# A change to a kernel

A Trainium2 kernel in Tile for eight cores. Each change is traced through the code before it is run; then its result is given, and at the end why.

## The inputs

From the reference program:

~~~python
kernel_name = 'mk_macaron_d1_jaxref_r4_98a085'
_drawn_inputs = setup_float32
def setup_float32(seed: int=0):
    np.random.seed(seed)
    _w = jnp.asarray
    def _L0_attn_setup():
        import jax, jax.numpy as jnp
        import numpy as np
        B, T = (4, 512)
        D_MODEL = 256
        N_HEADS = 8
        HEAD_DIM = 64
        KV_LRANK = 64
        def _orthogonalize_per_head(w):
            chunks = w.reshape(N_HEADS, HEAD_DIM, D_MODEL)
            def ns(m):
                A = m @ m.T
                Bm = 1.5 * jnp.eye(HEAD_DIM, dtype=m.dtype) - 0.5 * A
                return Bm @ m
            return jax.vmap(ns)(chunks).reshape(w.shape)
        key = jax.random.key(0)
        ks = jax.random.split(key, 6)
        def lin(k, out_dim, in_dim):
            bound = 1.0 / np.sqrt(in_dim)
            return jax.random.uniform(k, (out_dim, in_dim), jnp.float32, -bound, bound)
        Wq = _orthogonalize_per_head(lin(ks[0], N_HEADS * HEAD_DIM, D_MODEL))
        return {'x': jax.random.normal(ks[1], (B, T, D_MODEL), jnp.float32), 'Wq': Wq, 'Wkv_down': lin(ks[2], KV_LRANK, D_MODEL), 'Wk_up': lin(ks[3], N_HEADS * HEAD_DIM, KV_LRANK), 'Wv_up': lin(ks[4], N_HEADS * HEAD_DIM, KV_LRANK), 'Wo': lin(ks[5], D_MODEL, N_HEADS * HEAD_DIM)}
    _L0_attn_in = _L0_attn_setup()
    def _L0_ffn_setup():
        import jax, jax.numpy as jnp
        import numpy as np
        B, S, H, I, E = (2, 1024, 256, 128, 8)
        key = jax.random.key(0)
        ks = jax.random.split(key, 5)
        scale_h = 1.0 / np.sqrt(H)
        scale_i = 1.0 / np.sqrt(I)
        return {'hidden_states': jax.random.normal(ks[0], (B, S, H), dtype=jnp.float32), 'gate_w': jax.random.normal(ks[1], (E, H), dtype=jnp.float32) * scale_h, 'w_gate': jax.random.normal(ks[2], (E, I, H), dtype=jnp.float32) * scale_h, 'w_up': jax.random.normal(ks[3], (E, I, H), dtype=jnp.float32) * scale_h, 'w_down': jax.random.normal(ks[4], (E, H, I), dtype=jnp.float32) * scale_i}
    _L0_ffn_in = _L0_ffn_setup()
    _d = {'L0_attn_x': _L0_attn_in['x'], 'L0_attn_Wq': _L0_attn_in['Wq'], 'L0_attn_Wkv_down': _L0_attn_in['Wkv_down'], 'L0_attn_Wk_up': _L0_attn_in['Wk_up'], 'L0_attn_Wv_up': _L0_attn_in['Wv_up'], 'L0_attn_Wo': _L0_attn_in['Wo'], 'L0_ffn_gate_w': _L0_ffn_in['gate_w'], 'L0_ffn_w_gate': _L0_ffn_in['w_gate'], 'L0_ffn_w_up': _L0_ffn_in['w_up'], 'L0_ffn_w_down': _L0_ffn_in['w_down']}
    _x0 = _d['L0_attn_x']
    _d['L0_attn_x'] = jax.random.normal(jax.random.fold_in(jax.random.key(0), 1), (4, 1024, 256), dtype=_x0.dtype)
    del _x0
    return _d
def setup_float32(seed=0):
    import zlib
    import numpy as np
    out = dict(_drawn_inputs(seed))
    spreads = {}
    factors = {'L0_attn_Wq': 3.989,
     'L0_attn_Wkv_down': 4.05,
     'L0_attn_Wk_up': 3.821,
     'L0_attn_Wv_up': 3.5,
     'L0_attn_Wo': 3.448}
    for name, (base, spread) in spreads.items():
        noise = np.random.default_rng([zlib.crc32(name.encode()), seed]).standard_normal(out[name].shape)
        drawn = base * np.exp(spread * noise) if base else spread * noise
        out[name] = jnp.asarray(drawn.astype(out[name].dtype))
    for name, factor in factors.items():
        out[name] = (out[name] * factor).astype(out[name].dtype)
    return out
def setup_inputs():
    return {k: jnp.asarray(v).astype(jnp.bfloat16) for k, v in setup_float32(0).items()}
~~~

## The kernel

This version passes the check below.

~~~python
import contextlib
import concourse.bass as bass
import concourse.tile as tile
from concourse import mybir
from concourse.libnrt import PhysicalAddress, get_dma_mask_from_physical, logical_to_physical_core_id
from concourse.masks import make_identity
F32 = mybir.dt.float32
BF = mybir.dt.bfloat16
HF = mybir.dt.float16
ALU = mybir.AluOpType
ACT = mybir.ActivationFunctionType
AX = mybir.AxisListType
ENG = mybir.EngineType
T = 4
D = 256
E = 8
SHIFT = 60.0
def _core(arm, rank):
    logical = arm.logical - arm.logical % 8 + rank
    phys = logical_to_physical_core_id(logical, arm.node_id_4)
    pa = PhysicalAddress.from_phys(phys, node_id=arm.node_id_4)
    return pa, get_dma_mask_from_physical(arm.pa.phys, phys)
def kernel(tc, ins, outs):
    nc = tc.nc
    v, s, g, pe = nc.vector, nc.scalar, nc.gpsimd, nc.tensor
    out = outs[0]
    x_d = ins["L0_attn_x"][:, :, :].flatten_outer_dims()
    with contextlib.ExitStack() as st:
        const = st.enter_context(tc.tile_pool(name="const", bufs=1))
        work = st.enter_context(tc.tile_pool(name="work", bufs=2))
        ps = st.enter_context(tc.tile_pool(name="ps", bufs=2, space=bass.MemoryType.PSUM))
        def bank(tag, name, shape, dt=F32):
            return ps.tile(list(shape), dt, name=name, tag=tag, bufs={"S": 3, "gut": 2}.get(tag, 1))
        x_sb = const.tile([128, T, D], BF, name="x_sb")
        x_v = x_d.rearrange("(p t) d -> p t d", t=T)
        wg_sb = const.tile([128, E, D], BF, name="wg_sb")
        wu_sb = const.tile([128, E, D], BF, name="wu_sb")
        gw_sb = const.tile([8, D], BF, name="gw_sb")
        wg_v = ins["L0_ffn_w_gate"][:, :, :].rearrange("e i d -> i e d")
        wu_v = ins["L0_ffn_w_up"][:, :, :].rearrange("e i d -> i e d")
        nc.sync.dma_start(out=x_sb[:, 0:2], in_=x_v[:, 0:2])
        nc.scalar.dma_start(out=x_sb[:, 2:4], in_=x_v[:, 2:4])
        nc.sync.dma_start(out=gw_sb[:], in_=ins["L0_ffn_gate_w"][:, :])
        nc.scalar.dma_start(out=wu_sb[:, 0:4], in_=wu_v[:, 0:4])
        nc.sync.dma_start(out=wg_sb[:, 0:4], in_=wg_v[:, 0:4])
        nc.scalar.dma_start(out=wu_sb[:, 4:8], in_=wu_v[:, 4:8])
        nc.sync.dma_start(out=wg_sb[:, 4:8], in_=wg_v[:, 4:8])
        wd_sb = const.tile([128, E, 2, 128], BF, name="wd_sb")
        nc.sync.dma_start(out=wd_sb[:], in_=ins["L0_ffn_w_down"][:, :, :].rearrange("e (h a) i -> h e a i", a=2))
        wkv_sb = const.tile([64, D], BF, name="wkv_sb")
        nc.sync.dma_start(out=wkv_sb[:], in_=ins["L0_attn_Wkv_down"][:, :])
        wq_sb = const.tile([128, 4, D], BF, name="wq_sb")
        nc.sync.dma_start(out=wq_sb[:], in_=ins["L0_attn_Wq"][:, :].rearrange("(j o) d -> o j d", o=128))
        warm = const.tile([128, 512], HF, name="warm")
        v.memset(warm[:], 1.0)
        idh = const.tile([128, 128], HF, name="idh")
        idb = const.tile([128, 128], BF, name="idb")
        make_identity(nc, idh[:])
        make_identity(nc, idb[:])
        mhalf = const.tile([128, T], F32, name="mhalf")
        g.memset(mhalf[:], -0.5)
        em8 = const.tile([128, E], F32, name="em8")
        g.iota(em8[:], pattern=[[1, E]], base=-E, channel_multiplier=0, allow_small_or_imprecise_dtypes=True)
        ones_h = warm[:, 0:128]
        bias_c = const.tile([128, 1], F32, name="bias_c")
        g.memset(bias_c[:], -SHIFT)
        wk_bd = const.tile([128, 4, 128], BF, name="wk_bd")
        wv_bd = const.tile([128, 4, 128], BF, name="wv_bd")
        g.memset(wk_bd[:], 0.0)
        g.memset(wv_bd[:], 0.0)
        for w_bd, nm in ((wk_bd, "L0_attn_Wk_up"), (wv_bd, "L0_attn_Wv_up")):
            src = ins[nm][:, :].rearrange("(j two o) r -> two o j r", two=2, o=64)
            for a in range(2):
                nc.sync.dma_start(out=w_bd[a * 64:(a + 1) * 64, :, a * 64:(a + 1) * 64], in_=src[a])
        wo_sb = const.tile([128, 2, 512], BF, name="wo_sb")
        nc.sync.dma_start(out=wo_sb[:], in_=ins["L0_attn_Wo"][:, :].rearrange("(a m) o -> m a o", a=2))
        CW = 256 + 2 * 66
        mine = const.tile([128, 2, CW], HF, name="mine")
        peer = const.tile([128, 2, CW], HF, name="peer")
        def latT(kv, kt):
            return kv[:, kt // 2, (kt % 2) * 128:(kt % 2 + 1) * 128]
        def ltok(kv, kt):
            o = 256 + (kt % 2) * 66
            return kv[:, kt // 2, o:o + 65]
        def ltoks(c):
            return mine[:, c, 256:].rearrange("p (t r) -> p t r", t=2)
        for c in range(2):
            g.memset(ltoks(c)[:, :, 64:66], 1.0)
        gath = const.tile([128, 8, T, D], BF, name="gath")
        osb = const.tile([128, T, D], BF, name="osb")
        cctx = tc.collective(replica_groups=[list(range(8))], shared_outs=[peer[:], gath[:]], sems=5)
        cc = st.enter_context(cctx)
        s.preload_act_table(ACT.Silu)
        pw = bank("S", "pw", [128, 512])
        for _ in range(9):
            pe.matmul(pw[:], lhsT=ones_h, rhs=warm[:], start=True, stop=True)
        def layernorm(src, n, nm, tag="misc", ev=None):
            stats = work.tile([128, n, 6], F32, name="stats" + nm)
            mv = work.tile([128, n, 2], F32, name="mv" + nm)
            vpe = work.tile([128, n], F32, name="vpe" + nm)
            rstd = work.tile([128, n], F32, name="rstd" + nm)
            xn = work.tile([128, n, D], HF, name="xn" + nm)
            for t in range(n):
                v.bn_stats(stats[:, t, :], src(t))
            for t in range(n):
                v.bn_aggr(mv[:, t, :], stats[:, t, :])
            v.tensor_scalar_add(vpe[:], mv[:, :, 1], 1e-5)
            g.tensor_tensor(out=rstd[:], in0=vpe[:], in1=mhalf[:, :n], op=ALU.pow)
            for t in range(n):
                v.tensor_scalar(out=xn[:, t, :], in0=src(t), scalar1=mv[:, t, 0:1], scalar2=rstd[:, t:t + 1],
                                op0=ALU.subtract, op1=ALU.mult)
            pt = bank(tag, "pt_x", [128, 2, n, 128], HF)
            for t in range(n):
                for c in range(2):
                    last = pe.transpose(pt[:, c, t, :], xn[:, t, c * 128:(c + 1) * 128], idh[:])
            xnT = work.tile([128, 2, n, 128], HF, name="xnT" + nm)
            (ev or v.tensor_copy)(xnT[:], pt[:])
            return xn, xnT, last
        def route(xn, xnT, n, nm, tag="misc", out=None):
            pl = bank(tag, "pl", [128, n, E])
            for t in range(n):
                for c in range(2):
                    pe.matmul(pl[:, t, :], lhsT=xnT[:, c, t, :], rhs=gwT[:, c, :], start=(c == 0), stop=(c == 1))
            mx = work.tile([128, n], F32, name="mx" + nm)
            v.tensor_reduce(out=mx[:], in_=pl[:], axis=AX.X, op=ALU.max)
            th = work.tile([128, n], F32, name="th" + nm)
            with tc.high_priority():
                s.activation(th[:], mx[:], ACT.Tanh, scale=0.5)
            eq = work.tile([128, n, E], F32, name="eq" + nm)
            v.tensor_tensor(out=eq[:], in0=pl[:], in1=mx[:].unsqueeze(2).to_broadcast([128, n, E]), op=ALU.is_equal)
            v.tensor_tensor(out=eq[:], in0=eq[:], in1=em8[:].unsqueeze(1).to_broadcast([128, n, E]), op=ALU.mult)
            rw = work.tile([128, n], F32, name="rw" + nm)
            v.tensor_scalar(out=rw[:], in0=th[:], scalar1=0.5, scalar2=0.5, op0=ALU.mult, op1=ALU.add)
            drw = work.tile([128, n, 128], HF, name="drw" + nm)
            for t in range(n):
                v.tensor_scalar_mul(drw[:, t, :], idh[:], rw[:, t:t + 1])
            px = bank(tag, "px", [128, 2, n, 128])
            for c in range(2):
                for t in range(n):
                    pe.matmul(px[:, c, t, :], lhsT=xn[:, t, c * 128:(c + 1) * 128], rhs=drw[:, t, :], start=True, stop=True)
            xsT = out[0] if out else work.tile([128, 2, n * 128], HF, name="xsT" + nm)
            v.tensor_copy(xsT if out else xsT[:], px[:].rearrange("p c t q -> p c (t q)"))
            sel = work.tile([128, n], F32, name="sel" + nm)
            v.tensor_reduce(out=sel[:], in_=eq[:], axis=AX.X, op=ALU.min)
            dsel = work.tile([128, n, 128], HF, name="dsel" + nm)
            for t in range(n):
                v.tensor_scalar_mul(dsel[:, t, :], idh[:], sel[:, t:t + 1])
            psel = bank(tag, "psel", [128, n * 128])
            pe.matmul(psel[:], lhsT=ones_h, rhs=dsel[:].rearrange("p t q -> p (t q)"), start=True, stop=True)
            selb = out[1] if out else work.tile([128, n * 128], BF, name="selb" + nm)
            with tc.high_priority():
                s.copy(selb if out else selb[:], psel[:])
            return xsT, selb
        def gate_up(pg, pu, e, xsT):
            for w, p in ((wgT, pg), (wuT, pu)):
                for c in range(2):
                    pe.matmul(p, lhsT=w[:, c, e, :], rhs=xsT[:, c, :], start=(c == 0), stop=(c == 1))
        class Experts:
            def __init__(self, xsT, selb, n, m, nm, tag, mul, silu=False):
                self.xsT, self.selb, self.n, self.m, self.nm, self.tag, self.mul, self.silu = xsT, selb, n, m, nm, tag, mul, silu
                self.steps = E // m
                self.h = {}
            def act(self, i):
                n, m, q, nm = self.n, self.m, self.n * 128, self.nm
                gu = bank(self.tag, "gu", [128, 2, m * q])
                for k in range(m):
                    gate_up(gu[:, 0, k * q:(k + 1) * q], gu[:, 1, k * q:(k + 1) * q], i * m + k, self.xsT)
                th = work.tile([128, m * q], BF, name="th" + nm)
                with tc.high_priority():
                    self.last = s.activation(th[:], gu[:, 0, :], ACT.Silu if self.silu else ACT.Tanh,
                                             scale=1.0 if self.silu else 0.5)
                um = work.tile([128, m, q], BF, name="um" + nm)
                for k in range(m):
                    v.scalar_tensor_tensor(out=um[:, k, :], in0=self.selb, scalar=float(i * m + k - E),
                                           in1=gu[:, 1, k * q:(k + 1) * q], op0=ALU.is_equal, op1=ALU.mult)
                ga = th
                if not self.silu:
                    ga = work.tile([128, m * q], BF, name="ga" + nm)
                    v.scalar_tensor_tensor(out=ga[:], in0=th[:], scalar=1.0, in1=gu[:, 0, :], op0=ALU.add, op1=ALU.mult)
                self.h[i] = h = work.tile([128, m * q], BF, name="h" + nm, bufs=3)
                eng = self.mul[i] if isinstance(self.mul, (list, tuple)) else self.mul
                eng.tensor_tensor(out=h[:], in0=um[:].rearrange("p i q -> p (i q)"), in1=ga[:], op=ALU.mult)
            def down(self, i):
                n, m, q = self.n, self.m, self.n * 128
                if i == 0:
                    self.py = bank("py", "py", [128, n, D])
                for k in range(m):
                    for t in range(n):
                        pe.matmul(self.py[:, t, :], lhsT=self.h[i][:, k * q + t * 128:k * q + (t + 1) * 128],
                                  rhs=wdT[:, i * m + k].rearrange("p a m -> p (a m)"),
                                  start=(i == 0 and k == 0 and t == 0), stop=(i == self.steps - 1 and k == m - 1),
                                  skip_group_check=True)
            def run(self, lo=0, hi=None):
                for i in range(lo, self.steps if hi is None else hi):
                    self.act(i)
                    if i:
                        self.down(i - 1)
                if hi is None:
                    self.down(self.steps - 1)
        def ffn_out(py, dst, src, n, k=0.25):
            for t in range(n):
                v.scalar_tensor_tensor(out=dst(t).rearrange("p (m a) -> p a m", a=2),
                                       in0=py[:, t, :].rearrange("p (a m) -> p a m", a=2), scalar=k,
                                       in1=src(t).rearrange("p (m a) -> p a m", a=2), op0=ALU.mult, op1=ALU.add)
        def tiles(buf, t0):
            return lambda t: buf[:, t0 + t, :]
        gwT = const.tile([128, 2, E], BF, name="gwT")
        pt = bank("gut", "pt_gw", [128, 2, E], BF)
        for c in range(2):
            pe.transpose(pt[:, c, :], gw_sb[:, c * 128:(c + 1) * 128], idb[:8, :8])
        s.copy(gwT[:], pt[:])
        wgT = const.tile([128, 2, E, 128], BF, name="wgT")
        wuT = const.tile([128, 2, E, 128], BF, name="wuT")
        wdT = const.tile([128, E, 2, 128], BF, name="wdT")
        def gu_weights(half):
            for dst, srct in ((wuT, wu_sb), (wgT, wg_sb)):
                pt = bank("S", "pt_w", [128, 2, 4, 128], BF)
                for e in range(4):
                    for c in range(2):
                        pe.transpose(pt[:, c, e, :], srct[:, 4 * half + e, c * 128:(c + 1) * 128], idb[:])
                for c in range(2):
                    s.copy(dst[:, c, 4 * half:4 * half + 4, :], pt[:, c])
        def d_weights(half):
            pt = bank("pc", "pt_wd", [128, 4, 2, 128], BF)
            for e in range(4):
                for a in range(2):
                    pe.transpose(pt[:, e, a, :], wd_sb[:, half * 4 + e, a, :], idb[:])
            (s.copy, v.tensor_copy)[half](wdT[:, half * 4:half * 4 + 4], pt[:])
        r1 = []
        xn, xnT, last_t = layernorm(tiles(x_sb, 0), 2, "a")
        r1.append(route(xn, xnT, 2, "a"))
        with tc.issue_after(last_t.ins):
            gu_weights(0)
        xn, xnT, _ = layernorm(tiles(x_sb, 2), 2, "a", "gut")
        r1.append(route(xn, xnT, 2, "a", "gut"))
        with tc.issue_after(last_t.ins):
            gu_weights(1)
            d_weights(0)
            d_weights(1)
        x1 = const.tile([128, T, D], F32, name="x1")
        qbd = const.tile([128, T, 4, 2, 128], HF, name="qbd")
        def project(c):
            ev = (s.copy, v.tensor_copy)[c]
            hn, hT, _ = layernorm(tiles(x1, 2 * c), 2, "a", "misc", ev)
            hTf = hT[:].rearrange("p c t q -> p c (t q)")
            pk = bank("gut", "pk", [128, 256])
            for cc2 in range(2):
                pe.matmul(pk[:], lhsT=wkvT[:, cc2].rearrange("p a r -> p (a r)"), rhs=hTf[:, cc2, :],
                          start=(cc2 == 0), stop=(cc2 == 1))
            ev(mine[:, c, 0:256], pk[:])
            pkt = bank("gut", "pkt", [128, 2, 64])
            for t in range(2):
                for cc2 in range(2):
                    pe.matmul(pkt[:, t, :], lhsT=hT[:, cc2, t, :], rhs=wkvT[:, cc2, 0, :], start=(cc2 == 0), stop=(cc2 == 1))
            ev(ltoks(c)[:, :, 0:64], pkt[:])
            for jj in range(2):
                pq = bank("gut", "pq", [128, 2, 2, 128])
                for i in range(2):
                    for cc2 in range(2):
                        pe.matmul(pq[:, i].rearrange("p t q -> p (t q)"), lhsT=m_sb[:, cc2, 2 * jj + i, :], rhs=hTf[:, cc2, :],
                                  start=(cc2 == 0), stop=(cc2 == 1))
                for a in range(2):
                    (s.copy, v.tensor_copy)[a](
                        qbd[a * 64:(a + 1) * 64, 2 * c:2 * c + 2, 2 * jj:2 * jj + 2, a, :].rearrange("p t i q -> p i t q"),
                        pq[a * 64:(a + 1) * 64])
        for a in range(2):
            v.memset(qbd[(1 - a) * 64:(2 - a) * 64, :, :, a, :], 0.0)
        wkvT = const.tile([128, 2, 2, 64], HF, name="wkvT")
        m_sb = const.tile([128, 2, 4, 128], HF, name="m_sb")
        fa = Experts(r1[0][0], r1[0][1][:], 2, 1, "e1", "S", g, True)
        fb = Experts(r1[1][0], r1[1][1][:], 2, 1, "e1", "S", (g,) * 6 + (v, v), True)
        fa.run()
        ffn_out(fa.py, tiles(x1, 0), tiles(x_sb, 0), 2, 0.5)
        pt = bank("gut", "pt_kv", [128, 2, 64], BF)
        for c in range(2):
            pe.transpose(pt[:, c, :], wkv_sb[:, c * 128:(c + 1) * 128], idb[:64, :64])
        for a in range(2):
            s.copy(wkvT[:, :, a, :], pt[:])
        for c in range(2):
            pm = bank("gut", "pm", [128, 4, 128])
            for j in range(4):
                pe.matmul(pm[:, j, :], lhsT=wq_sb[:, j, c * 128:(c + 1) * 128], rhs=wk_bd[:, j, :], start=True, stop=True)
            s.mul(m_sb[:, c], pm[:], 0.125)
        project(0)
        fb.run(0, 6)
        def send(i, c):
            for arm in tc.SwitchCoreId([ENG.Pool]):
                pa, mask = _core(arm, (arm.logical % 8) ^ 1)
                cc.remote_dma(peer[:, c], mine[:, c], remote_sem=cc.sems[i], pid=pa.pnc, routing_id=pa.rid,
                              dma_engine_mask=mask)
        ctxn = const.tile([128, T, 4, 128], HF, name="ctxn")
        recs = const.tile([128, T, 2, 2, 2], F32, name="recs")
        x2 = const.tile([128, T, D], F32, name="x2")
        class Group:
            def __init__(self, t, kv, combos):
                self.t, self.kv, self.combos = t, kv, combos
                sc = bank("S", "sc", [128, 2, 256])
                for i, (j, kt) in enumerate(combos):
                    pe.matmul(sc[:, i, :], lhsT=latT(kv, kt), rhs=qbd[:, t, j].rearrange("p a q -> p (a q)"),
                              start=True, stop=True)
                self.p = work.tile([128, 2, 2, 128], BF, name="p_sb", bufs=24)
                s.activation(self.p[:].rearrange("p i a q -> p i (a q)"), sc[:], ACT.Exp, bias=-SHIFT)
        def reduce(t, jp, groups):
            pc = bank("pc", "pc", [128, 2, 2, 65])
            for n, gr in enumerate(groups):
                for i, (j, kt) in enumerate(gr.combos):
                    for a in range(2):
                        pe.matmul(pc[:, j % 2, a, :], lhsT=gr.p[:, i, a, :], rhs=ltok(gr.kv, kt),
                                  start=(n == 0 and i == 0 and a == 0), stop=(n == len(groups) - 1), skip_group_check=True)
            rec = recs[:, t, jp]
            v.reciprocal(rec, pc[:, :, :, 64])
            v.tensor_tensor(out=ctxn[:, t, 2 * jp:2 * jp + 2, :].rearrange("p j (a r) -> p j a r", a=2),
                            in0=pc[:, :, :, 0:64], in1=rec.unsqueeze(3).to_broadcast([128, 2, 2, 64]), op=ALU.mult)
        def quarter(t, kv, jp, c):
            return [Group(t, kv, [(j, 2 * c), (j, 2 * c + 1)]) for j in (2 * jp, 2 * jp + 1)]
        send(0, 0)
        fb.run(6)
        with tc.issue_after(fb.last.ins):
            s.preload_act_table(ACT.Exp)
        ffn_out(fb.py, tiles(x1, 2), tiles(x_sb, 2), 2, 0.5)
        project(1)
        cc.wait_inc(cc.sems[0], 16, acquire=[peer[:, 0]])
        early = {}
        for kv in (mine, peer):
            for t in range(2):
                for jp in range(2):
                    early.setdefault((t, jp), []).extend(quarter(t, kv, jp, 0))
        send(1, 1)
        cc.wait_inc(cc.sems[1], 16, acquire=[peer[:, 1]])
        woT = const.tile([128, 4, 256], BF, name="woT")
        pt = bank("gut", "pt_wo", [128, 4, 256], BF)
        for j in range(4):
            for a in range(2):
                pe.transpose(pt[:, j, a * 128:(a + 1) * 128], wo_sb[:, a, j * 128:(j + 1) * 128], idb[:])
        v.tensor_copy(woT[:], pt[:])
        w2 = const.tile([128, 4, 256], HF, name="w2")
        for k in range(2):
            pm = bank("gut", "pw2", [128, 2, 256])
            for jj in range(2):
                j = 2 * k + jj
                pe.matmul(pm[:, jj, :], lhsT=wv_bd[:, j, :], rhs=woT[:, j, :], start=True, stop=True)
            v.tensor_copy(w2[:, 2 * k:2 * k + 2], pm[:])
        for t in range(2):
            for kv in (mine, peer):
                for jp in range(2):
                    early[t, jp].extend(quarter(t, kv, jp, 1))
            for jp in range(2):
                reduce(t, jp, early[t, jp])
        for t in range(2, T):
            for jp in range(2):
                reduce(t, jp, [gr for c in range(2) for kv in (mine, peer) for gr in quarter(t, kv, jp, c)])
        def at2(buf, t):
            sl = buf[:, t:t + 1] if isinstance(t, int) else buf[:, bass.ds(t, 1)]
            return sl.rearrange("p o d -> p (o d)") if len(buf.shape) == 3 else sl.rearrange("p o j r -> p (o j r)")
        def out_proj(t):
            ct = at2(ctxn, t)
            pt = bank("misc", "pt_c", [128, 4, 128], HF)
            for j in range(4):
                pe.transpose(pt[:, j, :], ct[:, j * 128:(j + 1) * 128], idh[:])
            ctT = work.tile([128, 4, 128], HF, name="ctT")
            v.tensor_copy(ctT[:], pt[:])
            po = bank("misc", "po", [128, 256])
            for j in range(4):
                pe.matmul(po[:], lhsT=ctT[:, j, :], rhs=w2[:, j, :], start=(j == 0), stop=(j == 3))
            v.tensor_tensor(out=at2(x2, t), in0=po[:], in1=at2(x1, t), op=ALU.add)
        xs_all = const.tile([128, T, 2, 128], HF, name="xs_all")
        sb_all = const.tile([128, T, 128], BF, name="sb_all")
        def chain(t):
            out_proj(t)
            xn, xnT, _ = layernorm(lambda _: at2(x2, t), 1, "b")
            route(xn, xnT, 1, "b", out=(at2(xs_all, t).rearrange("p (c q) -> p c q", c=2), at2(sb_all, t)))
        def ffn2(t, tag, silu=False, mul=g):
            f2 = Experts(at2(xs_all, t).rearrange("p (c q) -> p c q", c=2), at2(sb_all, t), 1, 2, "e2" + tag, tag, mul, silu)
            f2.t = t
            return f2
        def fin2(f2):
            ffn_out(f2.py, lambda _: at2(osb, f2.t), lambda _: at2(x2, f2.t), 1, 0.5 if f2.silu else 0.25)
        for t in range(T):
            with tc.high_priority():
                chain(t)
        ok = work.tile([128, T * 8], F32, name="ok")
        rf = recs[:].rearrange("p t i j a -> p (t i j a)")
        v.tensor_scalar(out=ok[:], in0=rf, scalar1=2.0 ** -100, scalar2=None, op0=ALU.is_ge)
        v.scalar_tensor_tensor(out=ok[:], in0=rf, scalar=2.0 ** 100, in1=ok[:], op0=ALU.is_le, op1=ALU.mult)
        okm = work.tile([128, 1], HF, name="okm")
        v.tensor_reduce(out=okm[:], in_=ok[:], axis=AX.X, op=ALU.min)
        pf = bank("py", "pf", [1, 1])
        pe.matmul(pf[:], lhsT=okm[:], rhs=ones_h[:, 0:1], start=True, stop=True)
        flag = const.tile([1, 1], mybir.dt.int32, name="flag")
        v.tensor_copy(flag[:], pf[:])
        for t in range(2):
            f2 = ffn2(t, "gut")
            f2.run()
            fin2(f2)
        def exact():
            qf = qbd[:].rearrange("p t j a q -> p (t j) a q")
            cf = ctxn[:].rearrange("p t j r -> p (t j) r")
            with tc.For_i(0, T) as t:
                with tc.For_i(0, 4) as j:
                    i = t * 4 + j
                    for a in range(2):
                        sp = []
                        mxs = work.tile([128, 2], F32, name="mxs")
                        for h, kv in enumerate((mine, peer)):
                            sq = bank("S", "sq", [128, 2, 256])
                            for c in range(2):
                                pe.matmul(sq[:, c, :], lhsT=qf[:, bass.ds(i, 1), a, :].rearrange("p o q -> p (o q)"),
                                          rhs=kv[:, c, 0:256], start=True, stop=True)
                            v.tensor_reduce(out=mxs[:, h:h + 1], in_=sq[:].rearrange("p c k -> p (c k)"), axis=AX.X, op=ALU.max)
                            sp.append(sq)
                        nm = work.tile([128, 1], F32, name="nmx")
                        v.tensor_reduce(out=nm[:], in_=mxs[:], axis=AX.X, op=ALU.max, negate=True)
                        pt = bank("gut", "pt_p", [128, 8, 128], BF)
                        for h in range(2):
                            pq = work.tile([128, 512], BF, name="pq_sb")
                            s.activation(pq[:], sp[h][:].rearrange("p c k -> p (c k)"), ACT.Exp, bias=nm[:])
                            for k in range(4):
                                pe.transpose(pt[:, 4 * h + k, :], pq[:, k * 128:(k + 1) * 128], idb[:])
                        pT = work.tile([128, 8, 128], BF, name="pT_sb")
                        v.tensor_copy(pT[:], pt[:])
                        po = bank("pc", "pcx", [128, 65])
                        for k in range(8):
                            pe.matmul(po[:], lhsT=pT[:, k, :], rhs=ltok((mine, peer)[k // 4], k % 4), start=(k == 0), stop=(k == 7))
                        rc = work.tile([128, 1], F32, name="rcx")
                        v.reciprocal(rc[:], po[:, 64:65])
                        v.tensor_scalar(out=cf[:, bass.ds(i, 1), a * 64:(a + 1) * 64].rearrange("p o r -> p (o r)"),
                                        in0=po[:, 0:64], scalar1=rc[:], scalar2=None, op0=ALU.mult)
                chain(t)
                f2 = ffn2(t, "gut")
                f2.run()
                fin2(f2)
        count = nc.values_load(flag[0:1, 0:1], min_val=0, max_val=128)
        with tc.If(count < 128):
            exact()
        of = out[:, :, :].flatten_outer_dims().rearrange("(r p t) d -> r p t d", r=8, t=T)
        def gather(i, lo, hi):
            for arm in tc.SwitchCoreId([ENG.Pool, ENG.SP]):
                r = arm.logical % 8
                if r == 0:
                    nc.sync.dma_start(out=of[0][:, lo:hi], in_=osb[:, lo:hi])
                    n = sum(get_dma_mask_from_physical(_core(arm, q)[0].phys, arm.pa.phys).bit_count() for q in range(1, 8))
                    cc.wait_inc(cc.sems[2 + i], n, acquire=[gath[:, :, lo:hi]])
                    for q in range(1, 8, 2):
                        q2 = min(q + 2, 8)
                        nc.sync.dma_start(out=of[q:q2, :, lo:hi].rearrange("r p t d -> p r t d"), in_=gath[:, q:q2, lo:hi])
                else:
                    pa, mask = _core(arm, 0)
                    cc.remote_dma(gath[:, r, lo:hi], osb[:, lo:hi], remote_sem=cc.sems[2 + i], pid=pa.pnc,
                                  routing_id=pa.rid, dma_engine_mask=mask)
        s.preload_act_table(ACT.Silu)
        gather(0, 0, 2)
        f2 = ffn2(2, "S", True)
        f2.run()
        fin2(f2)
        f3 = ffn2(3, "gut", True, (g, g, v, v))
        f3.run(0, 2)
        gather(1, 2, 3)
        f3.run(2)
        fin2(f3)
        gather(2, 3, 4)
def input_shard_spec():
    return {"L0_attn_x": (("core_a", "core_b"), "hbm", None)}
~~~

## The check

Each version is built for the chip and then run in the instruction-level simulator with its race detector on. The run must end, and the outputs must be finite and agree with the reference within bounds. A version can fail by a data race, a semaphore race, a deadlock, NaN or inf, wrong values, a read of memory that it has not written, or a refusal by the build. The simulator fills memory that was never written with NaN and refuses most reads of bytes that still belong to an earlier tile. Tile gives a tile its slot at its first write; tiles of one tag take their slots in the order in which the code first writes them, while other ready work may be reordered; a deadlock over slots is found when the kernel is built.

## Change 1, to the kernel above

~~~diff
--- before.py
+++ after.py
@@ -267,8 +267,8 @@
             v.memset(qbd[(1 - a) * 64:(2 - a) * 64, :, :, a, :], 0.0)
         wkvT = const.tile([128, 2, 2, 64], HF, name="wkvT")
         m_sb = const.tile([128, 2, 4, 128], HF, name="m_sb")
-        fa = Experts(r1[0][0], r1[0][1][:], 2, 1, "e1", "S", g, True)
-        fb = Experts(r1[1][0], r1[1][1][:], 2, 1, "e1", "S", (g,) * 6 + (v, v), True)
+        fa = Experts(r1[0][0], r1[0][1][:], 2, 1, "e1", "S", v, True)
+        fb = Experts(r1[1][0], r1[1][1][:], 2, 1, "e1", "S", (v, v, g, g, v, v, v, v), True)
         fa.run()
         ffn_out(fa.py, tiles(x1, 0), tiles(x_sb, 0), 2, 0.5)
         pt = bank("gut", "pt_kv", [128, 2, 64], BF)
@@ -389,9 +389,11 @@
         flag = const.tile([1, 1], mybir.dt.int32, name="flag")
         v.tensor_copy(flag[:], pf[:])
         for t in range(2):
-            f2 = ffn2(t, "gut")
+            f2 = ffn2(t, "gut", False, (g, v)[t])
             f2.run()
             fin2(f2)
+        f2b = ffn2(2, "S", False, v)
+        f2b.run(0, 2)
         def exact():
             qf = qbd[:].rearrange("p t j a q -> p (t j) a q")
             cf = ctxn[:].rearrange("p t j r -> p (t j) r")
@@ -432,6 +434,7 @@
         count = nc.values_load(flag[0:1, 0:1], min_val=0, max_val=128)
         with tc.If(count < 128):
             exact()
+            f2b.run(0, 2)
         of = out[:, :, :].flatten_outer_dims().rearrange("(r p t) d -> r p t d", r=8, t=T)
         def gather(i, lo, hi):
             for arm in tc.SwitchCoreId([ENG.Pool, ENG.SP]):
@@ -447,12 +450,10 @@
                     pa, mask = _core(arm, 0)
                     cc.remote_dma(gath[:, r, lo:hi], osb[:, lo:hi], remote_sem=cc.sems[2 + i], pid=pa.pnc,
                                   routing_id=pa.rid, dma_engine_mask=mask)
-        s.preload_act_table(ACT.Silu)
         gather(0, 0, 2)
-        f2 = ffn2(2, "S", True)
-        f2.run()
-        fin2(f2)
-        f3 = ffn2(3, "gut", True, (g, g, v, v))
+        f2b.run(2)
+        fin2(f2b)
+        f3 = ffn2(3, "gut", False, v)
         f3.run(0, 2)
         gather(1, 2, 3)
         f3.run(2)
~~~

### Trace

1. The diff, hunk by hunk.
 - `fa` and `fb` change the engine of the product into `h`. `fa` goes from `g` to `v`; `fb` goes from `(g,)*6+(v,v)` to `(v, v, g, g, v, v, v, v)`. Tags `S`, `he1`, `ume1`.
 - `ffn2(t, "gut", False, (g, v)[t])` changes the product engine for t=1.
 - New `f2b = ffn2(2, "S", False, v)` and `f2b.run(0, 2)` before the branch. Tags `S`, `py`, `the2S`, `ume2S`, `gae2S`, `he2S`; reads `xs_all`, `sb_all` at t=2.
 - A second `f2b.run(0, 2)` inside `with tc.If(count < 128):`.
 - The Silu preload goes. The old `f2` becomes `f2b.run(2)` plus `fin2(f2b)`. `f3` becomes tanh form on `v`.

2. Engine moves for `fa`, `fb` and t=1. `eng.tensor_tensor(out=h[:], in0=um, in1=ga)` has all operands as BF tiles in SBUF on 128 partitions from partition 0, so either engine may run it. `fb.mul` has 8 entries for steps=E//1=8, indices 0..7. `(g, v)[t]` covers t=0 and 1. `h` has three buffers and `down(i-1)` follows `act(i)`; the dependency through the tile is unchanged in kind. Closed.

3. Removed Silu and the preload. With `silu=False`, `act` uses Tanh with scale 0.5, builds `ga=(th+1)*gu`, and `fin2` selects k=0.25. Since x·sigmoid(x)=0.5·x·(1+tanh(x/2)), and route weights enter through `rw`, the factor 0.25 is 0.5 times the 0.5 used on the Silu path. The two forms agree. The Trainium skill's page on activation LUTs puts tanh in `exp_and_others`, and loads are placed before an activation that needs them, so the preload was not a correctness line. Closed.

4. Space. `gae2S` is the new tag: [128, 256] BF is 512 B, two buffers, 1 KiB per partition. The other `e2S` tags existed with the old `f2` (`"S", True`). PSUM: `S` 3, `gut` 2, `misc`, `pc`, `py` one each, 8 banks. `gu` for n=1, m=2 is 2·256·4 = 2048 B, one bank. Growth is small and the banks fit.

5. Early `f2b.run(0, 2)`. m=2, steps=4. Trips: i=0 runs `act(0)` (experts 0,1), writing h0. i=1 runs `act(1)` (experts 2,3), writing h1, then `down(0)`, which executes `self.py = bank("py", "py", ...)` and accumulates h0 with `start` at i=0,k=0,t=0. `hi` is 2, so no final `down`. Left open: h1 unread, py holding step 0. Inputs `xs_all`, `sb_all` and `x2` for t=2 are written by `chain(2)` earlier. Legal so far.

6. Second `f2b.run(0, 2)` in the `If`. Question: which Python objects do the post-branch lines use? The body is traced whether or not the chip takes it. `act(0)` executes `self.h[i] = h = work.tile(...)`, rebinding `self.h[0]` to h0'; `act(1)` rebinds `self.h[1]` to h1'; `down(0)` rebinds `self.py` to py'. Nothing puts the old tiles back after the block. Thus after the branch the object names h1' and py', whose only writers so far are inside the branch.

7. After the branch: `f2b.run(2)` has hi=None, range(2, 4). i=2: `act(2)` writes a fresh h2, then `down(1)` runs `lhsT=self.h[1][...]` into `self.py`. So it reads h1' and accumulates (`start` is False) on py'. i=3: `act(3)`, `down(2)`. Then `down(3)` and `fin2` reads py'.

8. Is the branch taken on these inputs? `flag` counts partitions whose `recs` all lie in [2^-100, 2^100], and `count < 128` takes it. Scores: the Wq row norm is about 0.77·3.99 ≈ 3.1; the Wkv row norm about 0.577·4.05 ≈ 2.3; the Wk_up row norm about 0.577·3.82 ≈ 2.2. So k has spread about 5.2, and the score over 64 terms times 0.125 has spread about 16. A row maximum over 1024 keys is near 50. With SHIFT 60 the log of a sum is near -10, far from ±69. All 128 partitions give 1, the count is 128, and the branch is skipped.

9. Skipped branch, py'. Tag `py` has one bank. py (step 0), then the py of `exact`, then py' all sit in that bank. On the skipped path the bank still physically holds the sum of step 0 from the earlier tile, so the numbers would happen to be right there, but they belong to the earlier tile py.

10. Skipped branch, h1'. Could the same coincidence cover h? Tag `he2S` has three slots and is used only by `f2b`. First writes in code order: h0, h1, h0', h1'. Taking slots in turn, h0 gets 0, h1 gets 1, h0' gets 2, h1' gets 0, free again after `down(0)`. Then `down(1)` reads slot 0, which on the skipped path holds h0, experts 0 and 1, against `wdT` of experts 2 and 3. If the free pool hands out slots differently, h1' may sit in slot 2, never written, or in slot 1, holding h1. In each case the bytes read were not written under the name h1'. The check refuses most reads of bytes that still belong to an earlier tile, and a never-written slot is NaN.

11. Does any line write h1' outside the branch? `act(1)` is called for `f2b` only in the two `run(0, 2)` calls; the first wrote h1, and the second is conditional. `run(2)` starts at i=2. No writer exists on the skipped path.

12. Remaining places. `f3` is created after the branch, its `run(0, 2)` and `run(2)` are both unconditional, and its `py` comes after `fin2(f2b)` in code order, so the single `py` slot frees. `gather` lines and semaphores 2..4 are unaltered; `osb[:, 0:2]` is complete before `gather(0, 0, 2)`. On the taken path, `f2b.run(0, 2)` follows `exact()`, which rebuilds `xs_all`, so that path would be coherent.

13. Weighing. The certain fault is that `down(1)` after the branch reads h1', written only in a block that these inputs skip; it is met at the first matmul of that `down`, ahead of `fin2`. Wrong expert products or NaN would follow if the read went through. The forecast is a refused read of another tile's data or of unwritten memory.

Verdict before the run: it reads memory that it has not written, or goes out of bounds (chance of passing: 6 in 100).

### Result

The version read memory that it had not written, or went out of bounds.

~~~text
concourse.bass_interp.WorkerFailure: Worker process crashed during simulation: 1 (exit code 1), 2 (exit code 1), 3 (exit code 1), 4 (exit code 1), 5 (exit code 1), 6 (exit code 1), 7 (exit code 1), 8 (exit code 1)
Worker 1 raised RuntimeError: Attempt to read data for sbuf tensor he2S_3033 (id: 343) accessed memory that's potentially conflicting with
- he2S_2726 (line 180, id: 289)
(The other workers' errors are in this exception's `raised`, and on stderr.)
~~~

## Trying a fix

Steps 6, 7, 10 and 11 found this: he2S_3033 is the branch's h1', and he2S_2726 is an earlier holder of its bytes. Both `run(0, 2)` calls must share tiles. Since `py` has one slot, `exact` must borrow `f2b.py` instead of allocating.

~~~diff
--- before.py
+++ after.py
@@ -161,4 +161,5 @@
                 self.steps = E // m
                 self.h = {}
+                self.py = None
             def act(self, i):
                 n, m, q, nm = self.n, self.m, self.n * 128, self.nm
@@ -178,10 +179,12 @@
                     ga = work.tile([128, m * q], BF, name="ga" + nm)
                     v.scalar_tensor_tensor(out=ga[:], in0=th[:], scalar=1.0, in1=gu[:, 0, :], op0=ALU.add, op1=ALU.mult)
-                self.h[i] = h = work.tile([128, m * q], BF, name="h" + nm, bufs=3)
+                if i not in self.h:
+                    self.h[i] = work.tile([128, m * q], BF, name="h" + nm, bufs=3)
+                h = self.h[i]
                 eng = self.mul[i] if isinstance(self.mul, (list, tuple)) else self.mul
                 eng.tensor_tensor(out=h[:], in0=um[:].rearrange("p i q -> p (i q)"), in1=ga[:], op=ALU.mult)
             def down(self, i):
                 n, m, q = self.n, self.m, self.n * 128
-                if i == 0:
+                if i == 0 and self.py is None:
                     self.py = bank("py", "py", [128, n, D])
                 for k in range(m):
@@ -430,4 +433,5 @@
                 chain(t)
                 f2 = ffn2(t, "gut")
+                f2.py = f2b.py
                 f2.run()
                 fin2(f2)
~~~

On the skipped path `down(1)` reads the h1 and py written before the branch. On the taken path the same tiles are rewritten, with `start` true at step 0. No space is added: h0, h1 and h2 fill the three slots, and h3 takes h0's. The remaining risk is Tile's release of h0, whose last use now lies inside the `If`, and the PSUM tile shared across the loop. Chance of passing: 85 in 100.

The patched version passed the check.

The pass confirms that the build accepts the shared tiles and that outputs agree on the path that the inputs take, by step 8 the skipped one; the branch's values and a chip remain untested. The patch cures the fault and gives up no part of the change. The cause's "must share tiles" is too wide: only h1 and py are read afterwards. Leaving `down(0)` until after the branch would spare `exact` the borrowed tile.

## Why change 1 failed

A tile read after a conditional block must be written on the path that skips the block; tracing the block rebinds Python attributes on either path. Before the change `f2` was created after the branch and ran all its steps there. A chip would likely be harmed too (not run): by the code, on the skipped path `down(1)` multiplies bytes not written as h1', and if they are the bytes of h0 the products are wrong.

The trace in hindsight. The forecast was right and by the real cause. Steps 6, 7 and 11 decided it. The result leaves step 10's choice of slot open: the refusal names an earlier `he2S` tile, which fits slot 0 or slot 1, but not which tile that is. Step 8's estimate that the branch is skipped rested on spreads, and the refusal fits it.

Step 12's remark "that path would be coherent" holds by the code for the failing version: the second `run(0, 2)` restarts at i=0, so on the taken path h1' and py' are both written before they are read. The patched version keeps that order, but there `exact` also accumulates in `f2b.py`, which `fin2` reads before the restart overwrites it.

To carry over. When work on a Python object that holds tiles is repeated inside a conditional block, check which tile its attributes name after the block, and whether the path that skips the block ever writes that tile.
